# A change to a kernel

A Trainium2 kernel in raw Bass. Each change is traced through the code before it is run; then its result is given, and at the end why.

## The inputs

From the reference program:

~~~python
kernel_name = 'mk_audio_tower_d1_tok_audfeat768_r4_b19ad9'
~~~

The reference program's inputs, by name, type and shape:

~~~text
x: float32 [32, 125, 192]
L0_tok_w: float32 [192, 1]
L0_tok_b: float32 [1]
L0_attn_w_qkv: float32 [576, 192]
L0_attn_b_qkv: float32 [576]
L0_attn_w_proj: float32 [192, 192]
L0_attn_b_proj: float32 [192]
L0_attn_sw_qkv: float32 [576]
L0_attn_sw_proj: float32 [192]
L0_attn_s_a1: float32 [1]
L0_attn_s_attn: float32 [1]
L0_attn_s_a2: float32 [1]
L0_attn_s_a3: float32 [1]
L0_ffn_scale: float32 [192]
L0_ffn_gate_w: float32 [16, 192]
L0_ffn_gate_b: float32 [16]
L0_ffn_w1: float32 [16, 192, 384]
L0_ffn_b1: float32 [16, 384]
L0_ffn_w2: float32 [16, 192, 192]
L0_ffn_b2: float32 [16, 192]
~~~

## The kernel

This version passes the check below. Parts that the changes do not touch are left out, as marked.

~~~python
from contextlib import ExitStack
import numpy as np
import concourse.bass as bass
from concourse import mybir
ALU = mybir.AluOpType
ACT = mybir.ActivationFunctionType
AX = mybir.AxisListType.X
F32 = mybir.dt.float32
F16 = mybir.dt.float16
BF16 = mybir.dt.bfloat16
I8 = mybir.dt.int8
I16 = mybir.dt.int16
I32 = mybir.dt.int32
U16 = mybir.dt.uint16
B, N, C = 32, 125, 192
KEEP = 88
H, DH = 12, 16
E, FF = 16, 192
T = B * KEEP
TT = T // 128
NQ = B // 4
NT = 3 * NQ
MAIN = 96
TAIL = 32
HC = 3
CA, CB = 128, C - 128
STEP = 256
TOPK = 4
REGION = T
NBLK = E * REGION // STEP
ROWS = 128 * NT
FILL = 1024
NFILL = -(-(NBLK + 1) * STEP // FILL)
NS = T * TOPK // STEP + E - 1
UNROLL = 8
ROW = 2 * C + 16
OUTSIDE = 65536
XS = 16.0
WS = 64.0
LN_EPS = 1e-5
C0 = 0.35815147
SPREAD = 112
G7 = 7.0 / (1.0 + float(np.exp(-1.702 * 7.0)))
TINY = 2.0 ** -60
NEG = -3.0e38
POS = 3.0e38
RATIO_M = float(np.float32((4.0 / 3.0) * (1.0 - 2.0 ** -9) * (1.0 + 2.0 ** -20))) * 2.0 ** 112
def audio_tower(nc, x, tok_w, tok_b, w_qkv, b_qkv, w_proj, b_proj, sw_qkv, sw_proj, s_a1, s_attn,
                s_a2, s_a3, ffn_scale, gate_w, gate_b, w1, b1, w2, b2, out):
    ctx = ExitStack()
    with ctx:
        def sb(name, shape, dt):
            return ctx.enter_context(nc.sbuf_tensor(name, shape, dt))
        def pb(name, shape, dt):
            return ctx.enter_context(nc.psum_tensor(name, shape, dt))
        def sem(name):
            return ctx.enter_context(nc.semaphore(name))
        out_rows = out.rearrange("b n c -> (b n) c")
        region = nc.dram_tensor("region", (NFILL * FILL // STEP, STEP, ROW), I16, kind="Internal").ap()
        region_rows = region.rearrange("k p c -> (k p) c")
        y_dram = nc.dram_tensor("expert_rows", (ROWS * TOPK, C), F32, kind="Internal").ap()
# ... lines 62 to 64 left out
        def carve(shape, dt, size):
            count = int(np.prod(shape)) * size
            words = (count + 3) // 4
            view = arena[:, used[0]:used[0] + words].bitcast(dt) if dt != F32 else arena[:, used[0]:used[0] + words]
            used[0] += words
            if len(shape) == 2:
                return view.rearrange("p (a b) -> p a b", a=shape[0])
            if len(shape) == 3:
                return view.rearrange("p (a b c) -> p a b c", a=shape[0], b=shape[1])
            return view
# ... lines 75 to 113 left out
        WA = sb("WA", [128, 768 + C], F16)
        WD = sb("WD", [128, 768 + C], F16)
# ... lines 116 to 177 left out
        dest = [sb(f"dest{i}", [128, 2], I32) for i in range(8)]
        rk = [sb(f"rk{i}", [128, 2], F32) for i in range(2)]
        rkj = [sb(f"rkj{i}", [128, 2, 4], F32) for i in range(2)]
        extra = sb("extra", [128, 3 * E], F32)
        stb = sb("stb", [128, NT, 6], F32)
        best = sb("best", [128, 3, 8], F32)
        keep4 = sb("keep4", [128, 3, 8], F32)
        keyv = sb("keyv", [128, 3, E], F32)
        slots = [sb(f"slots{i}", [128, 3, TOPK], I32) for i in range(3)]
        newton = sb("newton", [128, 2, 3], F32)
        first_slot = sb("first_slot", [128, E], F16)
        W4 = sb("W4", [128, NT, TOPK], F32)
        wsum = sb("wsum", [128, NT], F32)
        wrec = sb("wrec", [128, NT], F32)
        idt = sb("idt", [128, NT], F32)
        lowi = sb("lowi", [128, 128], F16)
        ones_h = sb("ones_h", [128, 128], F16)
        valid = sb("valid", [128, 3], F32)
        bad = sb("bad", [128, 3], F32)
        pcol = sb("pcol", [128, 4], F32)
        ebase = sb("ebase", [128, E], F32)
        eidx = sb("eidx", [128, E], F32)
        ones_e = sb("ones_e", [128, E], F32)
        cnt = sb("cnt", [128, E], F32)
        nbi = sb("nbi", [128, 2, E], I32)
        nbf = sb("nbf", [128, E], F32)
        ends = [sb(f"ends{i}", [128, 2 * E], F32) for i in range(2)]
        ejunk = sb("ejunk", [128, 3, E], F32)
        tv = sb("tv", [128, 12], F32)
        tdiag = sb("tdiag", [128, 2, 64], F16)
        tabi = sb("tabi", [128, 2, 80], I32)
        own = sb("own", [128, 64, 2], F32)
        packf = sb("packf", [128, 16, 4], F32)
        packh = sb("packh", [128, 16], F32)
        packi = sb("packi", [128, 8, 2], I32)
        packw = sb("packw", [128, 10], I32)
        digits = sb("digits", [128, 4], F32)
        pS = pb("pS", [128, 4, 512], F32)
        pP = pb("pP", [128, 2, 1024], BF16)
        pO = pb("pO", [128, 512], F32)
        pX = pb("pX", [128, 512], F32)
        proj_ps = pP[:, 1, 512:896].bitcast(F32)
        s_all = pS[:, :, 0:HC * KEEP]
        u_all = S_u[:, :, :].rearrange("p (j c) m -> p j (c m)", j=4)
        xsel_ps = [pS[:, 2 * i:2 * i + 2, :].rearrange("p b (t c) -> p (b t) c", t=2)[:, 0:3, 0:C] for i in range(2)]
        bc_ps = [pO[:, 0:4 * N].rearrange("p (b n) -> p b n", b=4), pX[:, 0:4 * N].rearrange("p (b n) -> p b n", b=4)]
        wT_ps = [pP[:, i, :].bitcast(F16) for i in range(2)]
        wpT_ps = pS[:, 3, :].bitcast(BF16)[:, 0:HC * C].rearrange("p (c n) -> p c n", c=HC)
        xT_ps = pX[:, 0:C].bitcast(F16).rearrange("p (k n) -> p k n", k=3)
        v_ps = pX[0:MAIN, 0:2 * C].rearrange("p (b c) -> p b c", b=2)
        first_ps = [pX] + [pS[:, j, :] for j in range(4)] + [pO]
        v_first = [bank[0:MAIN, 0:2 * C].rearrange("p (b c) -> p b c", b=2) for bank in (pX, pS[:, 0, :])]
        rT_ps = [pX[:, 0:C * m].bitcast(F16).rearrange("p (k n) -> p k n", k=3) for m in (2, 1)]
        expert_ps = pX[:, 0:3 * E].rearrange("p (i e) -> p i e", i=3)
        cnt_ps = pP[:, 0, :].bitcast(F32)[:, 0:E]
        tab_ps = pP[:, 1, :].bitcast(F32)[:, 0:2 * 64].rearrange("p (v t) -> p v t", v=2)
        hidG = [pS[:, i, 0:STEP] for i in range(2)]
        hidL = [pS[:, 2 + i, 0:STEP] for i in range(2)]
        hidC = [pP[:, i, :].bitcast(F32)[:, 0:STEP] for i in range(2)]
        y_ps = pX[:, 0:2 * C].rearrange("p (j c) -> p j c", j=2)
        tp_ps = pO[:, 0:3 * STEP // 2].bitcast(F16).rearrange("p (k n) -> p k n", k=3)
        names = """tok_loaded small_loaded pads_zeroed nat_loaded nat8 nat_wide zeroed wt_ps wt_done consts
            iota_ready masks_ready
            scored score_ready diag_ready bcast tied ranked picked gathered evac_x stat_a stat_b var1 root1
            norm1 high1 low1 pool_steps xT_tail xr_filled xr_drained qk_cast v_8 v_cast
            scores_ready u_ready max_ready w_ready g_ready rho_ready pow_ready sq_ready e_ready
            sum_ready sum1_ready ln_ready y_ready ratio_ready rb_ready p_ready pT_ready pTs_ready o_ready
            o8_ready oq_ready proj_ready pr_a pr_b resid stats2
            dve_chain root2 var2 ssq2 base_ready norm2 high2 low2 tT_drained ter_copied coeffs
            spread log_ready root_ready
            stage_scaled bias_scaled stage_high stage_low extra_loaded extra_scaled extra_high extra_low extra_zero
            rows_zeroed route_consts masked gsub_ready exp_ready slots_ready
            counted tabs_spread table_cols tabs_ready own_ready weights_ready
            tp_filled tp_drained h_ready l_done gs_ready a_ready hi_ready lo_ready lot_ready ave_ready te_copied mm2_done y_out dest_ready
            tails_zeroed rk_done combined out_stored""".split()
        s = {n: sem(n) for n in names}
        row_sent = [sem(f"row_sent{i}") for i in range(3)]
        step_loaded = [sem(f"step_loaded{i}") for i in range(4)]
        y_sent = [sem(f"y_sent{i}") for i in range(4)]
        y_loaded = [sem(f"y_loaded{i}") for i in range(NQ)]
        x_loaded = [sem(f"x_loaded{i}") for i in range(4)]
        stage_loaded = [sem(f"stage_loaded{i}") for i in range(2)]
        K_UQ, K_X, K_IX, K_GB, K_C, K_NB2, K_KK, K_CO, K_TINY = range(9)
        def k(col):
            return kf[:, col:col + 1]
        def low_halves(eng, pairs, full, done):
            eng.tensor_tensor(pairs[:, :, C:256], full[:, :, CA:C], pairs[:, :, CA:C], ALU.subtract).then_inc(done, 1)
            eng.tensor_tensor(pairs[:, :, 256:384], full[:, :, 0:CA], pairs[:, :, 0:CA], ALU.subtract).then_inc(done, 1)
        LAST = NT + 6
        def quad_at(st, phase):
            q = (st - phase) // 3
            return q if (st - phase) % 3 == 0 and 0 <= q < NQ else None
        COEFFS, NORM, TURN, GATE, RANK, SEND = 5, 6, 7, 7, 8, 9
        TAILQ = NQ - 2
        def fill_order():
            order = []
            for st in range(LAST):
                i, nxt = st % 3, st // 3 + 1 < NQ
                if nxt:
                    order += [(st, "qk", 1)] if i == 1 else [(st, "v", 0)] if i == 2 else [(st, "x", 0), (st, "x", 1)]
                    order += [(st, "qk", 2), (st, "qk", 3)] if i == 1 else []
                if nxt and i != 1:
                    order += [(st, "x", 2)] if i == 0 else [(st, "v", 1)]
                if quad_at(st, RANK) is not None:
                    order += [("rank", quad_at(st, RANK))]
                if quad_at(st, TURN) is not None:
                    order += [("rows", quad_at(st, TURN), m) for m in range(2)]
                if nxt and i == 1:
                    order += [(st, "qk", 4)]
                if quad_at(st, GATE) is not None:
                    order += [("gate", quad_at(st, GATE))]
                if nxt and i < 2:
                    order += [(st, "qk", 5 * i)]
            return {name: 11 + n for n, name in enumerate(order)}
        FILLS = fill_order()
        def fill(*name):
            return FILLS[name]
        def sends(st):
            return SENDS[st]
        SENDS, queue = [], []
        for st in range(LAST):
            if st <= NT and quad_at(st, SEND) is not None:
                queue += [(quad_at(st, SEND), n) for n in range(3 * TOPK)]
            if st > NT and quad_at(st, RANK) is not None:
                queue += [(quad_at(st, RANK), n) for n in range(3 * TOPK)]
            room = 5 if st == NT else len(queue) if st > NT else (1, 4, 7)[st % 3]
            SENDS.append(queue[:room])
            del queue[:room]
        def tile_slots(eng, slot):
            for st in range(LAST):
                slot(st, st, st // 3)
        COLUMNS = ((0, FF, 0), (FF + CA, 2 * FF, FF), (FF, FF + CA, 2 * CA))
        def step_slots(eng, begin, slot):
            last = NS // UNROLL
            for st in range(2 * UNROLL):
                if st % UNROLL == 0:
                    begin(st // UNROLL)
                slot(st, st, st // UNROLL)
            with eng.Fori(2, last) as it:
                begin(it)
                for u in range(UNROLL):
                    slot(2 * UNROLL + u, it * UNROLL + u, it)
            for st in range(UNROLL * last, NS + 7):
                if st % UNROLL == 0:
                    begin(st // UNROLL)
                slot(st, st, st // UNROLL)
        ROUTE_CONSTS = 38
        def active(st, lag):
            return lag <= st < NS + lag
        block = ctx.enter_context(nc.Block())
        @block.sync
        def _(sp):
            def small(dst, src):
                sp.dma_start(dst, src, allow_slow_non_contiguous=True).then_inc(s["small_loaded"], 16)
            sp.dma_start(wtok[:, :], tok_w.rearrange("c o -> (o c)").partition_broadcast(N)).then_inc(s["tok_loaded"], 16)
            for g in range(4):
                for lo, hi in ((0, SPREAD), (SPREAD, N)):
                    sp.dma_start(x_in[lo:hi, 8 * g:8 * g + 8, :],
                                 x[8 * g:8 * g + 8, lo:hi].rearrange("b n c -> n b c")).then_inc(x_loaded[g], 16)
            for col, v in enumerate((tok_b, s_a1, s_attn, s_a2, s_a3)):
                small(sc[:, col:col + 1], v.partition_broadcast(128))
            sp.dma_start(w_nat, w_qkv.rearrange("(j p) c -> p j c", p=MAIN)).then_inc(s["nat_loaded"], 16)
            sp.dma_start(wp_nat, w_proj.rearrange("(j p) c -> p j c", p=MAIN)).then_inc(s["nat_loaded"], 16)
            small(sw_n[:, 0:6], sw_qkv.rearrange("(j p) -> p j", p=MAIN))
            small(sw_n[:, 6:8], sw_proj.rearrange("(j p) -> p j", p=MAIN))
            small(vA[:, :], sw_qkv[2 * C:3 * C].partition_broadcast(128))
            small(vB[:, :], b_qkv[2 * C:3 * C].partition_broadcast(128))
            small(pA[:, :], sw_proj.partition_broadcast(128))
            small(pB[:, :], b_proj.partition_broadcast(128))
            small(fs[0:CA, 0:1], ffn_scale[0:CA].unsqueeze(1))
            for p in (0, 64):
                small(fs[p:p + CB, 1:2], ffn_scale[CA:C].unsqueeze(1))
            sp.wait_ge(s["pads_zeroed"], 2)
            for j in range(4):
                for dst, src in ((qkA, sw_qkv), (qkB, b_qkv)):
                    small(dst[32 * j:32 * j + DH, :],
                          src[0:2 * C].rearrange("(c j d) -> j d c", j=4, d=DH)[j])
            sp.wait_ge(s["extra_zero"], 1)
            gT = gate_w.rearrange("e c -> c e")
            for dst, src in ((extra[:, 0:E], gT[0:CA]), (extra[0:CB, E:2 * E], gT[CA:C]),
                             (extra[64:64 + CB, E:2 * E], gT[CA:C]),
                             (extra[64:65, 2 * E:3 * E], gate_b.partition_broadcast(1)),
                             (extra[96:97, 2 * E:3 * E], gate_b.partition_broadcast(1))):
                sp.dma_start(dst, src, allow_slow_non_contiguous=True).then_inc(s["extra_loaded"], 16)
            def load_pair(r, e):
                st, two = stage_in[r], bass.ds(e, 2)
                loads = [(st[:, :, 0:384], w1[two, 0:CA, :]), (st[:, :, 768:960], w2[two, 0:CA, :])]
                for p in (0, 64):
                    loads += [(st[p:p + CB, :, 384:768], w1[two, CA:C, :]), (st[p:p + CB, :, 960:1152], w2[two, CA:C, :])]
                for dst, src in loads:
                    sp.dma_start(dst, src.rearrange("e k f -> k e f")).then_inc(stage_loaded[r], 16)
                for p in (64, 96):
                    sp.dma_start(st[p:p + 1, :, 1152:1536], b1[two, :].unsqueeze(0)).then_inc(stage_loaded[r], 16)
                    sp.dma_start(st[p:p + 1, :, 1536:1728], b2[two, :].unsqueeze(0)).then_inc(stage_loaded[r], 16)
            sp.wait_ge(s["zeroed"], 8)
            def fill_rows(f):
                sp.dma_start(region_rows[FILL * f:FILL * f + FILL].rearrange("(p j) c -> p j c", p=128),
                             zrow[:, 0:ROW].unsqueeze(1).broadcast_to([128, FILL // 128, ROW])).then_inc(s["rows_zeroed"], 16)
            zwide = zrow[:, 0:2 * C].bitcast(F32).unsqueeze(1)
            y_rows = y_dram.rearrange("(q i p r) c -> i q p r c", i=3, p=128, r=TOPK)
            for dst in [y_rows[i, :, KEEP:MAIN] for i in range(3)] + [y_rows[2, :, MAIN + KEEP - 2 * TAIL:128]]:
                sp.dma_start(dst.rearrange("q p r c -> q (p r) c"),
                             zwide[0:NQ].broadcast_to([NQ, 8 * TOPK, C])).then_inc(s["rows_zeroed"], 16)
            for m in range(2):
                load_pair(m, 2 * m)
            sp.wait_ge(s["route_consts"], ROUTE_CONSTS)
            for m in range(2, E // 2 + 1):
                for f in range(*((0, 24) if m == 2 else (24, 34) if m == 3 else (34, NFILL) if m == 4 else (0, 0))):
                    fill_rows(f)
                if m < E // 2:
                    sp.wait_ge(s["stage_low"], 12 * (m - 1))
                    load_pair(m % 2, 2 * m)
            for r in range(3):
                sp.wait_ge(row_sent[r], 16 * 12 * len(range(r, NQ, 3)))
            sp.wait_ge(s["tabs_ready"], 1)
            def load_step(st, p, it):
                b = st % 4
                if st >= NS:
                    return
                k = sp.value_load(tabi[0:1, 1, bass.ds(p + 8, 1)], min_val=0, max_val=NBLK)
                if st >= 4:
                    sp.wait_ge(s["tp_filled"], p - 3)
                    sp.wait_ge(s["dest_ready"], p - 3)
                sp.dma_start(xb[b], region[bass.ds(k, 1)].rearrange("o (j p) c -> p (o j) c", p=128)).then_inc(step_loaded[b], 16)
            step_slots(sp, lambda it: None, load_step)
            for b in range(4):
                sp.wait_ge(y_sent[b], 32 * ((NS + 3 - b) // 4))
            for n in range(NT):
                sp.dma_start(ybuf[n], y_tiles[n]).then_inc(y_loaded[n // 3], 16)
            sp.wait_ge(s["out_stored"], 16 * 3 * NQ)
        @block.gpsimd
        def _(pool):
            pool.memset(qkA[:, :], 0.0).then_inc(s["pads_zeroed"], 1)
            pool.memset(qkB[:, :], 0.0).then_inc(s["pads_zeroed"], 1)
            pool.memset(extra[:, :], 0.0).then_inc(s["extra_zero"], 1)
            for t in (idf, idh, idb):
                pool.memset(t[:, :], 0.0).then_inc(s["iota_ready"], 1)
            pool.memset(ones[:, :], 1.0).then_inc(s["iota_ready"], 1)
            pool.memset(lower[:, :], 1.0).then_inc(s["iota_ready"], 1)
            pool.wait_ge(s["iota_ready"], 5)
            for t in (idf, idh, idb):
                pool.affine_select(out=t[:, :], in_=t[:, :], compare_op=ALU.not_equal, fill=1.0, base=0,
                                   pattern=[[-1, 128]], channel_multiplier=1).then_inc(s["masks_ready"], 1)
            pool.affine_select(out=lower[:, :], in_=lower[:, :], compare_op=ALU.is_gt, fill=0.0, base=0,
                               pattern=[[-1, N]], channel_multiplier=1).then_inc(s["masks_ready"], 1)
            pool.iota(iota[:, :], [[1, MAIN]], base=0, channel_multiplier=0,
                      allow_small_or_imprecise_dtypes=True).then_inc(s["masks_ready"], 1)
            for t in (WA[:, :], WD[:, :], zrow[:, :], stage_in[0][:, :, 1152:1728], stage_in[1][:, :, 1152:1728], vq[0][:, :, :, :], vq[1][:, :, :, :], wp_wide):
                pool.memset(t, 0.0).then_inc(s["zeroed"], 1)
            def low_extra():
                pool.wait_ge(s["extra_high"], 3)
                for done, (dst, a, b) in enumerate(((gws[:, 1, :], extra[:, 0:E], gws[:, 0, :]),
                                                    (gws[0:CB, 3, :], extra[0:CB, E:2 * E], gws[0:CB, 2, :]),
                                                    (gws[96:128, 3, :], extra[96:128, 2 * E:3 * E], gws[96:128, 3, :]))):
                    pool.wait_ge(s["extra_low"], done)
                    pool.tensor_tensor(dst, a, b, ALU.subtract).then_inc(s["extra_low"], 1)
            def low_pair(m, e, r, first, issued):
                st, two = stage_in[r], bass.ds(e, 2)
                pool.wait_ge(s["stage_high"], m * 8 + 8)
                parts = [(slice(0, 128), 0, w1s, a, b - a, to) for a, b, to in COLUMNS]
                parts += [(slice(0, CB), 2, w1s, 384 + a, b - a, to) for a, b, to in COLUMNS]
                parts += [(slice(0, 128), 0, w2s, 768, C, 0), (slice(0, CB), 2, w2s, 960, C, 0)]
                parts += [(slice(96, 128), 3, w1s, 1152 + a, b - a, to) for a, b, to in COLUMNS]
                parts += [(slice(96, 128), 3, w2s, 1536, C, 0)]
                for done, (rows, kind, ws, at, width, to) in enumerate(parts):
                    if done or not first:
                        pool.wait_ge(s["stage_low"], m * 12 + done)
                    if done == 8:
                        for ring, count in enumerate(issued):
                            if count:
                                pool.wait_ge(row_sent[ring], 16 * count)
                    pool.tensor_tensor(ws[rows, min(kind + 1, 3), two, to:to + width], st[rows, :, at:at + width],
                                       ws[rows, kind, two, to:to + width], ALU.subtract).then_inc(s["stage_low"], 1)
                pool.wait_ge(s["stage_low"], m * 12 + 12)
            def pick_tokens(g):
                if g >= 2:
                    pool.wait_ge(s["gathered"], g - 1)
                for j in range(4):
                    b = 4 * g + j
                    pool.wait_ge(s["ranked"], b + 1)
                    pool.tensor_scalar(pick[g % 2][:, j, :], iota[:, :], rank[:, b:b + 1], None,
                                       ALU.is_equal).then_inc(s["picked"], 1)
            pool.memset(lowi[:, :], 1.0).then_inc(s["route_consts"], 1)
            pool.memset(ones_h[:, :], 1.0).then_inc(s["route_consts"], 1)
            pool.memset(ones_e[:, :], 1.0).then_inc(s["route_consts"], 1)
            pool.memset(keep4[:, :, 4:8], NEG).then_inc(s["route_consts"], 1)
            pool.iota(idt[:, :], [[128, NT]], base=0, channel_multiplier=1,
                      allow_small_or_imprecise_dtypes=True).then_inc(s["route_consts"], 1)
            pool.iota(pcol[:, 0:4], [[0, 4]], base=0, channel_multiplier=1,
                      allow_small_or_imprecise_dtypes=True).then_inc(s["route_consts"], 1)
            pool.iota(ebase[:, :], [[REGION, E]], base=0, channel_multiplier=0,
                      allow_small_or_imprecise_dtypes=True).then_inc(s["route_consts"], 1)
            pool.iota(eidx[:, :], [[1, E]], base=1, channel_multiplier=0,
                      allow_small_or_imprecise_dtypes=True).then_inc(s["route_consts"], 1)
            pool.iota(first_slot[:, :], [[REGION // 128, E]], base=0, channel_multiplier=0,
                      allow_small_or_imprecise_dtypes=True).then_inc(s["route_consts"], 1)
            pool.wait_ge(s["route_consts"], 9)
            for t in [tEr] + tEb + avE:
                pool.memset(t[64:128, :], 0.0).then_inc(s["route_consts"], 1)
            pool.wait_ge(s["route_consts"], 18)
            pool.affine_select(out=lowi[:, :], in_=lowi[:, :], compare_op=ALU.is_ge, fill=0.0, base=0,
                               pattern=[[1, 128]], channel_multiplier=-1).then_inc(s["route_consts"], 1)
            routed = [18]
            for t, v in [(buf, XS) for buf in [tEr] + tEb] + [(buf, XS * WS) for buf in avE]:
                for row in (64, 96):
                    routed[0] += 1
                    pool.wait_ge(s["route_consts"], routed[0])
                    pool.memset(t[row:row + 1, :], v).then_inc(s["route_consts"], 1)
            pool.wait_ge(s["route_consts"], ROUTE_CONSTS - 1)
            pool.memset(zrow[:, 2 * C + 8:ROW].bitcast(F32), float(OUTSIDE // TOPK)).then_inc(s["route_consts"], 1)
            pool.wait_ge(s["route_consts"], ROUTE_CONSTS)
            pool.wait_ge(s["zeroed"], 8)
            pool.wait_ge(s["masks_ready"], 5)
            pool.wait_ge(s["score_ready"], 1)
            for g in range(NQ + 3):
                if g < NQ:
                    if g >= 4:
                        pool.wait_ge(s["bcast"], g - 3)
                    pool.tensor_tensor(diag[g % 4], idf[0:N, 0:N].unsqueeze(1).broadcast_to([N, 4, N]),
                                       scoreb[:, 4 * g:4 * g + 4].unsqueeze(2).broadcast_to([N, 4, N]),
                                       ALU.mult).then_inc(s["diag_ready"], 1)
                if g >= 3:
                    pick_tokens(g - 3)
                if g == 4:
                    low_extra()
                    pool.wait_ge(s["extra_low"], 3)
            def low_x(q):
                pool.wait_ge(s["norm1"], 3 * q + 3)
                pool.wait_ge(s["high1"], q + 1)
                low_halves(pool, xw, xn, s["low1"])
            def settled():
                pool.sem_inc(s["pool_steps"], 1)
            def cast_qk(st, r, c):
                pool.wait_ge(s["xr_drained"], fill(st if c else st - 1, "qk", c) + 1)
                settled()
                pool.tensor_copy((qT, kT)[c // HC][r][:, c % HC, :], qk8[:, c, :]).then_inc(s["qk_cast"], 1)
            def low_rows(q):
                pool.wait_ge(s["high2"], q + 1)
                low_halves(pool, rows[q % 3], tn, s["low2"])
            def send_row(q, n):
                i, m = n // TOPK, n % TOPK
                pool.wait_ge(s["slots_ready"], q + 1)
                pool.wait_ge(s["low2"], 2 * q + 2)
                pool.indirect_dma_start(region_rows, bass.IndirectOffsetOnAxis(ap=slots[q % 3][:, i, m:m + 1], axis=0),
                                        rows[q % 3][:, i, :].bitcast(I16), None, bounds_check=E * REGION - 1,
                                        oob_is_err=False).then_inc(row_sent[q % 3], 16)
            def cast_v(q, r, h):
                pool.wait_ge(s["v_8"], 2 * q + (h + 1))
                settled()
                for b in range(2):
                    pool.tensor_copy(vq[r][:, 2 * h + b, :, 0:DH],
                                     v8[0:MAIN, 2 * h + b, :].rearrange("p (h d) -> p h d", d=DH)).then_inc(s["v_cast"], 1)
            low_x(0)
            low_x(1)
            def slot(st, n, q):
                i, rn = st % 3, (st // 3 + 1) % 2
                pending = list(sends(st))
                if quad_at(st, TURN) is not None and quad_at(st, TURN) < TAILQ:
                    low_rows(quad_at(st, TURN))
                if st == NT:
                    for q_, n_ in pending[:2]:
                        send_row(q_, n_)
                    del pending[:2]
                if 2 <= st <= NT + 1:
                    pool.wait_ge(s["o8_ready"], n - 1)
                    if st >= 3:
                        pool.wait_ge(s["proj_ready"], n - 2)
                    settled()
                    pool.tensor_copy(oq[:, :], o8[:, :]).then_inc(s["oq_ready"], 1)
                if i == 0 and st < NT:
                    low_pair(q, q * 2, st // 3 % 2, st == 0,
                             [sum(q_ % 3 == ring for t in range(st) for q_, _ in sends(t)) for ring in range(3)])
                if pending and pending[0] == (0, 0):
                    pool.wait_ge(s["rows_zeroed"], 16 * NFILL + 64)
                if st // 3 + 1 < NQ:
                    if i == 1:
                        for c in range(2 * HC):
                            cast_qk(st, rn, c)
                            if pending:
                                send_row(*pending.pop(0))
                    if i == 2:
                        cast_v(q + 1, rn, 0)
                        cast_v(q + 1, rn, 1)
                if i == 2 and st // 3 + 2 < NQ:
                    low_x(q + 2)
                for q_, n_ in pending:
                    send_row(q_, n_)
            tile_slots(pool, slot)
            for r in range(3):
                pool.wait_ge(row_sent[r], 16 * 12 * len(range(r, NQ, 3)))
            for buf in act_f:
                pool.memset(buf[CB:128, 1, :], 0.0).then_inc(s["tails_zeroed"], 1)
            def send_rows(st, p, it):
                b = (st - 7) % 4
                if active(st, 7):
                    pool.wait_ge(s["y_out"], p - 6)
                    pool.wait_ge(s["dest_ready"], p - 6)
                    settled()
                    for j in range(2):
                        pool.indirect_dma_start(y_dram, bass.IndirectOffsetOnAxis(ap=dest[(st - 7) % 8][:, j:j + 1], axis=0),
                                                ysb[b][:, j, :], None, bounds_check=ROWS * TOPK - 1,
                                                oob_is_err=False).then_inc(y_sent[b], 16)
            step_slots(pool, lambda it: None, send_rows)
        @block.scalar
        def _(act):
            act.wait_ge(s["zeroed"], 8)
            act.wait_ge(s["nat8"], 8)
            act.activation(w_wide[:, :, 0:C], w_i8, ACT.Copy).then_inc(s["nat_wide"], 1)
            act.activation(w_wide[:, :, C:256], w_i8[:, :, CA:C], ACT.Copy).then_inc(s["nat_wide"], 1)
            for j in range(2):
                act.activation(wp_wide[:, j, :, 0:DH], wp_i8[:, j, :].rearrange("p (h d) -> p h d", d=DH),
                               ACT.Copy).then_inc(s["nat_wide"], 1)
            act.wait_ge(s["wt_ps"], 3)
            for dst, src in ((WA, wT_ps[0]), (WD, wT_ps[1])):
                act.activation(dst[:, 0:768].rearrange("p (g d) -> p g d", d=32)[:, :, 0:DH],
                               src[:, 0:2 * C].rearrange("p (g d) -> p g d", d=DH), ACT.Copy).then_inc(s["wt_done"], 1)
                act.activation(dst[:, 768:768 + C], src[:, 2 * C:3 * C], ACT.Copy).then_inc(s["wt_done"], 1)
            act.activation(WpT[:, :, :], wpT_ps, ACT.Copy).then_inc(s["wt_done"], 1)
            def high_extra():
                act.wait_ge(s["extra_scaled"], 1)
                for dst, src in ((gws[:, 0, :], extra[:, 0:E]), (gws[:, 2, :], extra[:, E:2 * E]),
                                 (gws[64:128, 3, :], extra[64:128, 2 * E:3 * E])):
                    act.activation(dst, src, ACT.Copy).then_inc(s["extra_high"], 1)
            def scale_bias(loaded, r):
                st = stage_in[r]
                act.wait_ge(stage_loaded[r], loaded)
                act.activation(st[64:128, :, 1152:1344], st[64:128, :, 1152:1344], ACT.Copy, scale=WS)
                act.activation(st[64:128, :, 1536:1728], st[64:128, :, 1536:1728], ACT.Copy, scale=WS)
                act.activation(st[64:128, :, 1344:1536], st[64:128, :, 1344:1536], ACT.Identity, scale=WS,
                               bias=one_ws[64:128, :]).then_inc(s["bias_scaled"], 1)
                act.activation(st[:, :, 768:1152], st[:, :, 768:1152], ACT.Copy, scale=WS)
            def scale_w1(r):
                st = stage_in[r]
                for h in range(2):
                    act.activation(st[:, :, 384 * h:384 * h + 384], st[:, :, 384 * h:384 * h + 384], ACT.Identity,
                                   scale=fs[:, h:h + 1]).then_inc(s["stage_scaled"], 1)
            def high_bias(m, e, r):
                act.wait_ge(s["bias_scaled"], m + 1)
                for a, b, to in COLUMNS:
                    act.activation(w1s[64:128, 3, bass.ds(e, 2), to:to + b - a], stage_in[r][64:128, :, 1152 + a:1152 + b],
                                   ACT.Copy).then_inc(s["stage_high"], 1)
                act.activation(w2s[64:128, 3, bass.ds(e, 2), :], stage_in[r][64:128, :, 1536:1728],
                               ACT.Copy).then_inc(s["stage_high"], 1)
                act.wait_ge(s["stage_scaled"], m * 2 + 2)
                act.activation(w2s[:, 0:4:2, bass.ds(e, 2), :].rearrange("p k e f -> p e k f"),
                               stage_in[r][:, :, 768:1152].rearrange("p e (k f) -> p e k f", k=2),
                               ACT.Copy).then_inc(s["stage_high"], 1)
            def high_w1(e, r):
                for a, b, to in COLUMNS:
                    act.activation(w1s[:, 0:4:2, bass.ds(e, 2), to:to + b - a].rearrange("p k e f -> p e k f"),
                                   stage_in[r][:, :, 0:768].rearrange("p e (k f) -> p e k f", k=2)[:, :, :, a:b],
                                   ACT.Copy).then_inc(s["stage_high"], 1)
            for q in range(NQ):
                act.wait_ge(s["gathered"], q + 1)
                act.activation(xsel[:, 3 * q:3 * q + 3, :], xsel_ps[q % 2], ACT.Copy).then_inc(s["evac_x"], 1)
                if q == 0:
                    high_extra()
                if q == 1:
                    act.wait_ge(s["consts"], 1)
                    scale_bias(160, 0)
                    scale_w1(0)
                if q == 2:
                    high_bias(0, 0, 0)
                    high_w1(0, 0)
            act.wait_ge(s["var1"], 1)
            act.activation(rs[:, 1, :], rs[:, 0, :], ACT.Sqrt).then_inc(s["root1"], 1)
            def high_x(q):
                act.wait_ge(s["norm1"], 3 * q + 3)
                act.activation(xw[:, :, 0:C], xn[:, :, :], ACT.Copy).then_inc(s["high1"], 1)
            def quant_qk(q, c, at, bank=pX):
                act.wait_ge(s["xr_filled"], at + 1)
                if c == 0:
                    act.wait_ge(s["qk_cast"], 6 * q)
                act.activation(qk8[:, c, :], bank[:, 0:384], ACT.Identity, scale=qkA[:, c:c + 1],
                               bias=qkB[:, c:c + 1]).then_inc(s["xr_drained"], 1)
            def quant_scores(n):
                act.wait_ge(s["scores_ready"], n + 1)
                act.activation(u_all, s_all, ACT.Identity, scale=k(K_UQ)).then_inc(s["u_ready"], 1)
            def high_rows(q):
                act.wait_ge(s["norm2"], 3 * q + 3)
                if q >= 3:
                    act.wait_ge(row_sent[q % 3], 16 * 12 * (q // 3))
                act.activation(rows[q % 3][:, :, 0:C], tn[:, :, :], ACT.Copy).then_inc(s["high2"], 1)
            def last_rows(q):
                act.wait_ge(s["tT_drained"], 2 * q + 2)
                if q >= 1:
                    act.wait_ge(s["xr_filled"], fill("gate", q - 1) + 1)
                act.activation(tEr[0:CB, :], xTr[0:CB, 2, :], ACT.Copy).then_inc(s["ter_copied"], 1)
            def row_log(q):
                act.wait_ge(s["spread"], q + 1)
                act.activation(rs[:, 5, 3 * q:3 * q + 3], rs[:, 4, 3 * q:3 * q + 3], ACT.Ln).then_inc(s["log_ready"], 1)
            def row_root(q):
                act.wait_ge(s["log_ready"], q + 1)
                act.activation(rs[:, 5, 3 * q:3 * q + 3], rs[:, 5, 3 * q:3 * q + 3], ACT.Exp,
                               scale=-0.5).then_inc(s["root_ready"], 1)
            def exp_gates(q):
                act.wait_ge(s["gsub_ready"], q + 1)
                act.activation(gates[q][:, :, :], gates[q][:, :, :], ACT.Exp, scale=1.0 / (XS * WS)).then_inc(s["exp_ready"], 1)
            def base_rows(n):
                act.activation(xsel[:, n, :], xsel[:, n, :], ACT.Identity, scale=rs[:, 1, n:n + 1],
                               bias=rs[:, 0, n:n + 1]).then_inc(s["base_ready"], 1)
            act.wait_ge(s["consts"], 1)
            high_x(0)
            for c in range(6):
                quant_qk(0, c, 3 + c, first_ps[c])
            high_x(1)
            quant_scores(0)
            def slot(st, n, q):
                i, nxt = st % 3, st // 3 + 1 < NQ
                if st < NT:
                    act.wait_ge(s["w_ready"], n + 1)
                    act.wait_ge(s["pow_ready"], n)
# ... lines 690 to 802 left out
        def _(dve):
            chain = [0]
            def link(ins):
                chain[0] += 1
                ins.then_inc(s["dve_chain"], 1)
                dve.wait_ge(s["dve_chain"], chain[0])
# ... lines 809 to 877 left out
            def stats_x(q):
                dve.wait_ge(s["evac_x"], q + 1)
                for i in range(3):
                    n = 3 * q + i
                    if n >= 3:
                        dve.wait_ge(s["stat_b"], n - 2)
                    dve.bn_stats(st6[:, i, :], xsel[:, n, :]).then_inc(s["stat_a"], 1)
                for i in range(3):
                    n = 3 * q + i
                    dve.wait_ge(s["stat_a"], n + 1)
                    dve.bn_aggr(mv[:, n, :], st6[:, i, :]).then_inc(s["stat_b"], 1)
# ... lines 889 to 914 left out
            def norm_x(q):
                for i in range(3):
                    if i == 0:
                        dve.wait_ge(s["low1"], 2 * q)
                    dve.tensor_scalar(xn[:, i, :], xsel[:, 3 * q + i, :], mv[:, 3 * q + i, 0:1],
                                      rs[:, 3, bass.ds(3 * q + i, 1)], ALU.subtract, ALU.mult).then_inc(s["norm1"], 1)
            def evac_xT(i, at):
                dve.wait_ge(s["xr_filled"], at + 1)
                dve.tensor_copy(xT[:, :, 3 * MAIN + TAIL * i:3 * MAIN + TAIL * (i + 1)], xT_ps[:, :, MAIN:128]).then_inc(s["xT_tail"], 1)
                dve.tensor_copy(xT[:, :, MAIN * i:MAIN * i + MAIN], xT_ps[:, :, 0:MAIN]).then_inc(s["xr_drained"], 1)
            def scale_v(q, h, at, bank=v_ps):
                dve.wait_ge(s["xr_filled"], at + 1)
                dve.wait_ge(s["v_8"], 2 * q + h)
                dve.tensor_tensor(vacc[0:MAIN], bank, vA[0:MAIN, :].unsqueeze(1).broadcast_to([MAIN, 2, C]),
                                  ALU.mult).then_inc(s["xr_drained"], 1)
            def quant_v(q, h, at):
                dve.wait_ge(s["xr_drained"], at + 1)
                if q:
                    dve.wait_ge(s["v_cast"], 4 * q + (2 * h - 2))
                dve.tensor_tensor(v8[0:MAIN, 2 * h:2 * h + 2, :], vacc[0:MAIN],
                                  vB[0:MAIN, :].unsqueeze(1).broadcast_to([MAIN, 2, C]), ALU.add).then_inc(s["v_8"], 1)
# ... lines 936 to 950 left out
            def row_coeffs(q):
                dve.wait_ge(s["stats2"], 3 * q + 3)
                for n in range(3 * q, 3 * q + 3):
                    ins = dve.bn_aggr(mv2[:, n, :], stb[:, n, :])
                link(ins)
                dve.tensor_scalar(rs[:, 4, 3 * q:3 * q + 3], mv2[:, 3 * q:3 * q + 3, 1], 1.0 + LN_EPS, LN_EPS * LN_EPS,
                                  ALU.mult, ALU.add).then_inc(s["spread"], 1)
            def norm_rows(q):
                cols = slice(3 * q, 3 * q + 3)
                dve.wait_ge(s["root_ready"], q + 1)
                link(dve.tensor_tensor(newton[:, 0, :], rs[:, 5, cols], rs[:, 5, cols], ALU.mult))
                link(dve.scalar_tensor_tensor(newton[:, 1, :], newton[:, 0, :], -0.5 * XS, rs[:, 4, cols], ALU.mult, ALU.mult))
                link(dve.scalar_tensor_tensor(rs[:, 5, cols], newton[:, 1, :], 1.5 * XS, rs[:, 5, cols], ALU.add, ALU.mult))
                dve.wait_ge(s["low2"], 2 * q)
                for i in range(3):
                    n = 3 * q + i
                    dve.tensor_scalar(tn[:, i, :], xsel[:, n, :], mv2[:, n, 0:1], rs[:, 5, n:n + 1], ALU.subtract,
                                      ALU.mult).then_inc(s["norm2"], 1)
            def low_tail(q):
                dve.wait_ge(s["high2"], q + 1)
                low_halves(dve, rows[q % 3], tn, s["low2"])
            def evac_rT(q, m):
                dve.wait_ge(s["xr_filled"], fill("rows", q, m) + 1)
                if q >= 1:
                    dve.wait_ge(s["ter_copied"], q)
                dst = xTr[:, :, 0:256] if m == 0 else xTr[:, :, 256:384]
                dve.tensor_copy(dst, rT_ps[m]).then_inc(s["xr_drained"], 1)
                if m == 1:
                    dve.wait_ge(s["xr_drained"], fill("rows", q, m) + 1)
                    dve.sem_inc(s["tT_drained"], 2)
# ... lines 981 to 1013 left out
            def order_experts(q):
                tiles = range(3 * q, 3 * q + 3)
                dve.wait_ge(s["masked"], q + 1)
                link(dve.tensor_tensor(ekey[:, 3 * q:3 * q + 3, :], masks[:, 3 * q:3 * q + 3, :],
                                       eidx[:, :].unsqueeze(1).broadcast_to([128, 3, E]), ALU.mult))
                for n in tiles:
                    ins = dve.max(order8[:, n, :], ekey[:, n, :])
                link(ins)
            def weigh(q):
                tiles = range(3 * q, 3 * q + 3)
                for i, n in enumerate(tiles):
                    ins = dve.tensor_tensor(hits[:, TOPK * i:TOPK * i + TOPK, :], ekey[:, n:n + 1, :].broadcast_to([128, TOPK, E]),
                                            order8[:, n, 0:TOPK].unsqueeze(2).broadcast_to([128, TOPK, E]), ALU.is_equal)
                link(ins)
                dve.wait_ge(s["exp_ready"], q + 1)
                for i in range(3):
                    ins = dve.tensor_tensor(hits[:, TOPK * i:TOPK * i + TOPK, :], hits[:, TOPK * i:TOPK * i + TOPK, :],
                                            gates[q][:, i:i + 1, :].broadcast_to([128, TOPK, E]), ALU.mult)
                link(ins)
                link(dve.tensor_reduce(W4[:, 3 * q:3 * q + 3, :].rearrange("p n r -> p (n r)"), hits[:, :, :], AX, ALU.add))
            def base_coeffs():
                dve.tensor_scalar(rs[:, 0, :], mv2[:, :, 1], LN_EPS, None, ALU.add).then_inc(s["var2"], 1)
                dve.wait_ge(s["root2"], 1)
                link(dve.reciprocal(rs[:, 2, :], rs[:, 1, :]))
                link(dve.scalar_tensor_tensor(rs[:, 0, :], mv2[:, :, 0], -1.0, rs[:, 2, :], ALU.mult, ALU.mult))
                dve.tensor_scalar(rs[:, 1, :], rs[:, 2, :], 1.0, None, ALU.add).then_inc(s["coeffs"], 1)
# ... lines 1040 to 1230 left out
            for q in range(NQ):
                for m in range(TOPK):
                    for i in range(3):
                        n = 3 * q + i
                        if m == 0:
                            dve.wait_ge(y_loaded[q], 48)
                        else:
                            dve.wait_ge(s["combined"], TOPK * 3 * q + 3 * m - 2 + i)
                        dve.scalar_tensor_tensor(xsel[:, n, :], ybuf[n][:, C * m:C * m + C], W4[:, n, m:m + 1], xsel[:, n, :],
                                                 ALU.mult, ALU.add).then_inc(s["combined"], 1)
        @block.tensor
        def _(pe):
            pe.wait_ge(s["masks_ready"], 5)
            def gather(g):
                pe.wait_ge(s["picked"], 4 * g + 4)
                if g >= 2:
                    pe.wait_ge(s["evac_x"], g - 1)
                for i in range(3):
                    pe.matmul(xsel_ps[g % 2][0:MAIN, i, :], pick[g % 2][:, i, :], x_in[:, 4 * g + i, :],
                              start=True, stop=True)
                    ins = pe.matmul(xsel_ps[g % 2][MAIN:128, i, :], pick[g % 2][:, 3, TAIL * i:TAIL * i + TAIL],
                                    x_in[:, 4 * g + 3, :], start=True, stop=True)
                ins.then_inc(s["gathered"], 1)
# ... lines 1254 to 1279 left out
            def transpose_x(i, at):
                pe.wait_ge(s["xr_drained"], at)
                src = xw[:, i, :]
                pe.transpose(xT_ps[:, 0, :], src[:, 0:CA], idh[:, :])
                pe.transpose(xT_ps[:, 1, :], src[:, 256:384], idh[:, :])
                pe.transpose(xT_ps[:, 2, :], src[:, CA:CA + 128], idh[:, :]).then_inc(s["xr_filled"], 1)
            def project_qk(q, c, at, bank=pX):
                pe.wait_ge(s["xr_drained"], at)
                pe.wait_ge(s["xT_tail"], 3 * q + 3)
                for kind, W in enumerate((WA, WA, WD)):
                    ins = pe.matmul(bank[:, 0:384], W[:, 128 * c:128 * c + 128], xT[:, kind, :],
                                    start=kind == 0, stop=kind == 2)
                ins.then_inc(s["xr_filled"], 1)
            def project_v(q, h, at, bank=v_ps):
                pe.wait_ge(s["xr_drained"], at)
                for b in range(2):
                    i = 2 * h + b
                    for kind, W in enumerate((WA, WA, WD)):
                        ins = pe.matmul(bank[:, b, :], xT[:, kind, MAIN * i:MAIN * i + MAIN], W[:, 768:768 + C], start=kind == 0, stop=kind == 2)
                ins.then_inc(s["xr_filled"], 1)
            def scores(n, Q, i, r):
                pe.wait_ge(s["qk_cast"], 6 * Q + 6)
                pe.wait_ge(s["u_ready"], n)
                for c in range(HC):
                    for rows, at, m, b in ((slice(0, MAIN), MAIN * i, MAIN, i),
                                           (slice(MAIN, 128), 3 * MAIN + TAIL * i, TAIL, 3)):
                        for j in range(4):
                            blk = slice(32 * j, 32 * j + 32)
                            ins = pe.matmul(pS[rows, j, KEEP * c:KEEP * c + KEEP], qT[r][blk, c, at:at + m],
                                            kT[r][blk, c, MAIN * b:MAIN * b + KEEP], start=True, stop=True)
                ins.then_inc(s["scores_ready"], 1)
# ... lines 1311 to 1320 left out
            def turn_rows(q, m):
                pe.wait_ge(s["low2"], 2 * q + 2)
                pe.wait_ge(s["xr_drained"], fill("rows", q, m))
                for i in ((0, 1), (2,))[m]:
                    src, cols = rows[q % 3][:, i, :], slice(128 * (i % 2), 128 * (i % 2) + 128)
                    for kind, lo in enumerate((0, 2 * CA, CA)):
                        ins = pe.transpose(rT_ps[m][:, kind, cols], src[:, lo:lo + 128], idh[:, :])
                ins.then_inc(s["xr_filled"], 1)
# ... lines 1329 to 1342 left out
                def times(n):
                    return masks[:, n:n + 1, :].broadcast_to([128, 3, E])
# ... lines 1345 to 1354 left out
            def count_rows():
                pe.wait_ge(s["pTs_ready"], 2 * NT)
                pe.matmul(cnt_ps, ones_h[:, :], first_slot[:, :], start=True, stop=False)
                for n in range(NT):
                    ins = pe.matmul(cnt_ps, ones_h[:, :], masks[:, n, :], start=False, stop=n == NT - 1)
                ins.then_inc(s["counted"], 1)
            def slot(st, n, q):
# ... lines 1362 to 1366 left out
                if st < NT - 1:
                    Q = q if (st + 1) % 3 else q + 1
# ... lines 1369 to 1400 left out
                if 2 <= st <= NT + 1:
                    pe.wait_ge(s["oq_ready"], n - 1)
                    if st >= 3:
                        pe.wait_ge(s["pr_a"], n - 2)
                    pe.wait_ge(s["pTs_ready"], 2 * n if st <= NT else 2 * NT)
                    for c in range(HC):
                        ins = pe.matmul(proj_ps, oq[:, 128 * c:128 * c + 128], WpT[:, c, :],
                                        start=c == 0, stop=c == HC - 1)
                    ins.then_inc(s["proj_ready"], 1)
                if 1 <= st <= NT:
                    ip, rp = (st - 1) % 3, ((st - 1) // 3) % 2
                    pe.wait_ge(s["pTs_ready"], 2 * n)
                    qp = q if st % 3 else q - 1
                    pe.wait_ge(s["v_cast"], 4 * qp + 4)
                    if st >= 2:
# ... lines 1416 to 1431 left out
            pe.wait_ge(s["pr_a"], NT)
            pe.wait_ge(s["xr_drained"], 11 + len(FILLS))
            pe.wait_ge(s["table_cols"], 1)
            pe.matmul(tab_ps, ones_h[:, :], tdiag[:, :, :], start=True, stop=True).then_inc(s["tabs_spread"], 1)
# ... lines 1436 to 1439 left out
            def load_experts(it):
                _, values = nc.values_load_multi_w_load_instructions(
                    packw[0:1, bass.ds(it, 2)], [mybir.EngineType.PE],
                    skip_runtime_bounds_check_because="each of the eight fields of four bits is cut out before it is used")
                words[:] = values
            def expert(u, lag):
                word, field = (words[1], u - lag) if u >= lag else (words[0], u - lag + UNROLL)
                return (word >> (4 * field)) & (E - 1)
            def products(st, p, it):
# ... lines 1449 to 1488 left out
_INS = ['x', 'L0_tok_w', 'L0_tok_b', 'L0_attn_w_qkv', 'L0_attn_b_qkv', 'L0_attn_w_proj', 'L0_attn_b_proj',
        'L0_attn_sw_qkv', 'L0_attn_sw_proj', 'L0_attn_s_a1', 'L0_attn_s_attn', 'L0_attn_s_a2', 'L0_attn_s_a3',
        'L0_ffn_scale', 'L0_ffn_gate_w', 'L0_ffn_gate_b', 'L0_ffn_w1', 'L0_ffn_b1', 'L0_ffn_w2', 'L0_ffn_b2']
_OUTS = [((B, KEEP, C), 'float32')]
def kernel(**inputs):
# ... lines 1494 to 1499 left out
    for name in _INS:
        a = _np.ascontiguousarray(inputs[name])
        arrays[f"in_{name}_dram"] = a
        args.append(nc.dram_tensor(f"in_{name}_dram", a.shape, _mybir.dt.from_np(a.dtype), kind="ExternalInput").ap())
    for i, (shape, dtype) in enumerate(_OUTS):
        dt = _mybir.dt.from_np(_np.dtype(dtype))
        args.append(nc.dram_tensor(f"out_{i}_dram", shape, dt, kind="ExternalOutput").ap())
    audio_tower(nc, *args)
    r = _run(nc, [arrays], core_ids=[0])
    got = tuple(r.results[0][f"out_{i}_dram"] for i in range(len(_OUTS)))
    return got[0]
~~~

## The check

Each version is built for the chip and then run in the instruction-level simulator with its race detector on. The run must end, and the outputs must be finite and agree with the reference within bounds. A version can fail by a data race, a semaphore race, a deadlock, NaN or inf, wrong values, a read of memory that it has not written, or a refusal by the build. The simulator fills memory that was never written with NaN and refuses most reads of bytes that still belong to an earlier tile.

## Change 1, to the kernel above

~~~diff
--- before.py
+++ after.py
@@ -300,7 +300,7 @@
                 queue += [(quad_at(st, SEND), n) for n in range(3 * TOPK)]
             if st > NT and quad_at(st, RANK) is not None:
                 queue += [(quad_at(st, RANK), n) for n in range(3 * TOPK)]
-            room = 5 if st == NT else len(queue) if st > NT else (1, 4, 7)[st % 3]
+            room = 5 if st == NT else len(queue) if st > NT else (3, 3, 6)[st % 3]
             SENDS.append(queue[:room])
             del queue[:room]
         def tile_slots(eng, slot):
@@ -532,12 +532,16 @@
             def slot(st, n, q):
                 i, rn = st % 3, (st // 3 + 1) % 2
                 pending = list(sends(st))
+                def send(count):
+                    for q_, n_ in pending[:count]:
+                        send_row(q_, n_)
+                    del pending[:count]
+                if pending and pending[0] == (0, 0):
+                    pool.wait_ge(s["rows_zeroed"], 16 * NFILL + 64)
                 if quad_at(st, TURN) is not None and quad_at(st, TURN) < TAILQ:
                     low_rows(quad_at(st, TURN))
-                if st == NT:
-                    for q_, n_ in pending[:2]:
-                        send_row(q_, n_)
-                    del pending[:2]
+                if st <= NT:
+                    send((3, 0, 3)[i] if st < NT else 2)
                 if 2 <= st <= NT + 1:
                     pool.wait_ge(s["o8_ready"], n - 1)
                     if st >= 3:
@@ -546,22 +550,21 @@
                     pool.tensor_copy(oq[:, :], o8[:, :]).then_inc(s["oq_ready"], 1)
                 if i == 0 and st < NT:
                     low_pair(q, q * 2, st // 3 % 2, st == 0,
-                             [sum(q_ % 3 == ring for t in range(st) for q_, _ in sends(t)) for ring in range(3)])
-                if pending and pending[0] == (0, 0):
-                    pool.wait_ge(s["rows_zeroed"], 16 * NFILL + 64)
+                             [sum(q_ % 3 == ring for t in range(st + 1) for q_, _ in sends(t)) for ring in range(3)])
                 if st // 3 + 1 < NQ:
                     if i == 1:
                         for c in range(2 * HC):
                             cast_qk(st, rn, c)
-                            if pending:
-                                send_row(*pending.pop(0))
+                            if 1 <= c <= 3:
+                                send(1)
                     if i == 2:
+                        send(1)
                         cast_v(q + 1, rn, 0)
                         cast_v(q + 1, rn, 1)
+                        send(1)
                 if i == 2 and st // 3 + 2 < NQ:
                     low_x(q + 2)
-                for q_, n_ in pending:
-                    send_row(q_, n_)
+                send(len(pending))
             tile_slots(pool, slot)
             for r in range(3):
                 pool.wait_ge(row_sent[r], 16 * 12 * len(range(r, NQ, 3)))
~~~

### Trace

1. The diff, hunk by hunk.
   - `room`: the per-slot quota for `st < NT` goes from (1, 4, 7) to (3, 3, 6). This moves which slot of `SENDS` holds each indirect DMA, and so touches `slots`, `rows`, `region` and `row_sent`.
   - Head of the Pool `slot`: a closure `send(count)`, the `rows_zeroed` wait moved to the top, and up to three sends issued before the `oq` copy.
   - `low_pair`'s `issued` list: `range(st)` becomes `range(st + 1)`.
   - The `i == 1` branch sends after c = 1, 2, 3. The `i == 2` branch sends around `cast_v`. The closing loop becomes `send(len(pending))`.
   No buffer, shape or semaphore is added.

2. The schedule by hand. NQ = 8, NT = 24, LAST = 30. With SEND = 9, quads 0 to 5 enter the queue at st = 9, 12, 15, 18, 21, 24. For st > NT, RANK = 8 brings quad 6 in at 26 and quad 7 at 29.
   New quotas: st 9 gets (0,0..2), st 10 gets (0,3..5), st 11 gets (0,6..11). 3 + 3 + 6 = 12, so each quad empties before the next one enters. Quad 4: 3 at 21, 3 at 22, 6 at 23.
   At 24 the room is 5, at 25 the remaining 7 go, then 12 at 26 and 12 at 29. The total is 96, which is 12 per quad. SP's wait on `row_sent`, `16 * 12 * len(range(r, NQ, 3))`, keeps its values of 576, 576 and 384.

3. Is each entry of `pending` sent exactly once? `send` iterates over the copy `pending[:count]` and then deletes that prefix; the closure mutates the list and does not rebind it.
   - st 9: 3 at the head, nothing left.
   - st 10: 0 at the head, one after each of c = 1, 2, 3, nothing left.
   - st 11: 3 at the head, 1 before the casts, 1 after, 1 at the end.
   - st 22: `st // 3 + 1 < NQ` is 8 < 8, false, so the final `send` issues all 3.
   - st 23: 3 at the head, 3 at the end.
   - st 24: 2, then 3, as before.
   - st 25 to 29: the head does not run, and the end sends everything.
   None is lost or doubled.

4. The `rows_zeroed` wait. It needs 16 * 45 + 64 = 784, with NFILL = ceil(177 * 256 / 1024) = 45. `pending[0] == (0, 0)` holds only at st 9, before `send(3)`, so every row send still follows the zero fill.
   Can the earlier position deadlock? It now stands before `low_pair(3)` at st 9. SP issues fills 0 to 23 at m = 2, 24 to 33 at m = 3 and 34 to 44 at m = 4.
   The wait in front of the last group is `stage_low` >= 24 (m = 3), met by the Pool's `low_pair` at st 0 and st 3. The m = 4 wait for 36 comes after the fills. No cycle exists.

5. `send_row` at the head of st 9: `slots_ready` >= 1 and `low2` >= 2.
   `low2` for quad 0 comes from the Pool's own `low_rows(0)` at st 7, the two halves giving 2. For quads 0 to 5, `low_rows` runs at st 7 + 3q and the head send at 9 + 3q.
   `slots_ready` comes from the vector engine in code left out (find_slots). Could the Pool now block in front of the `oq` copy that the vector engine needs in order to reach find_slots?
   The chain would be: the tensor engine's projection at st 9 waits `oq_ready` >= 8, which the Pool's copy at st 9 supplies, and `pr_a` may wait for that projection.
   The passing version already contains this very order at st 24. It issues (5,0) and (5,1) ahead of the `oq` copy with quad 5 ranked at st 23, and quad 0 is ranked at st 8: the same distance, 8 + 3q against 9 + 3q. There find_slots therefore completes without the `oq` copy of the slot.
   Slot 9 differs in having x, v and qk refills. Those need `low_x`, which ran in the Pool's previous slots (`low_x(q + 2)` at i == 2), so nothing printed ties them to Pool slot 9. The placement of find_slots inside a regular vector slot is not printed, so this remains the open point.

6. `low_pair`'s wait: `pool.wait_ge(row_sent[ring], 16 * count)` at done == 8. Does `st + 1` ask for something not yet issued? `low_pair` runs only at i == 0 and st < 24, where the quota is 3 and the head has sent all 3.
   - st 9: ring 0 count 3, wait 48, issued 3.
   - st 12: ring 0 192, ring 1 48, issued 12 and 3.
   - st 21: ring 0 24 sends, ring 1 15, ring 2 12, all issued.
   The count equals all sends issued up to that point, so no later increment can help meet the wait. The Trainium skill warns that two DMAs sharing a semaphore can fill each other's counts; a full total escapes that. Leaving `range(st)` would have waited on a partial total with more in flight; the diff avoids it.

7. Other readers of `row_sent`. ACT `high_rows(q)` for q >= 3 waits `16 * 12 * (q // 3)`. At q = 3 that is 192 on ring 0, exactly the twelve sends of quad 0, done at st 11. The thirteenth increment belongs to quad 3, whose send needs `low2` >= 8, which needs `high2` >= 4, which follows this wait. Ordered.
   NORM = 6 suggests `high_rows(3)` near st 15, and quad 0's sends end at st 11 as before. Nothing was pushed later.

8. Reuse of `rows` and `slots`. `low_rows(q)` waits `high2` >= q + 1, and `high_rows` has waited for the ring's earlier DMAs, so no write reaches `rows[q % 3]` while a send reads it. `slots[q % 3]` is rewritten in unseen code. Each quad's last sends stay at st 11 + 3q, so no rewrite gains a new neighbour later in the schedule.

9. Outstanding DMAs on the Pool queue. Before: 1 + 4 + 7 = 12 between two `low_pair` waits. After: 3 + 6 + 3 = 12 (st 10, 11, 12). After st 21 fewer remain unwaited than before. The descriptor load does not grow.

10. Neighbours on the Pool. `cast_qk` reads `qk8` and writes `qT`/`kT`; `cast_v` reads `v8`; `low_x` touches `xw` and `xn`; the `oq` copy touches `oq`. None shares bytes with `rows`, `slots` or `region`. Each cast keeps its own wait and `settled()`. The sends added around them carry waits already passed by st 10 or 11, so they can only delay the casts. Delay alone breaks no semaphore, since each consumer waits on a count.

11. Weighing. The counts match everywhere: 12 sends per quad, `issued` equal to the sends issued, 784 for the fills. The riskiest new access is the head send at st 9 + 3q, which waits `slots_ready` before the `oq` copy. The earlier `if st == NT` block already used that order for quad 5, which closes it as far as the printed lines allow. The remaining risk is a deadlock if find_slots sits differently in regular slots. The forecast is a pass.

Verdict before the run: it passes the check (chance of passing: 88 in 100).

### Result

The version passed the check. It also gave the right result on a Trainium2 chip.

## Why change 1 passed

A near version failed with a data race:

~~~text
RaceCondition: Serialization hazard (Pool instruction with Q7 core 6 reading SBUF partitions 96-111 then Pool instruction with Q7 core 0 reading SBUF partitions 96-111): the earlier instruction completes at semaphore $214 >= 48 and engine Pool has only waited for $214 >= 0 when the current instruction issues; two Q7 cores both reading, or both writing, the same 16 SBUF partitions at the same time can corrupt data and hang the Pool engine (seen on trn2 hardware). Make the Pool engine wait for the earlier instruction's completion before it issues the current one.
Earlier instruction:
[cut]
~~~

From that version to this one:

~~~diff
--- before.py
+++ after.py
@@ -551,5 +551,5 @@
                 if i == 0 and st < NT:
                     low_pair(q, q * 2, st // 3 % 2, st == 0,
-                             [sum(q_ % 3 == ring for t in range(st) for q_, _ in sends(t)) for ring in range(3)])
+                             [sum(q_ % 3 == ring for t in range(st + 1) for q_, _ in sends(t)) for ring in range(3)])
                 if st // 3 + 1 < NQ:
                     if i == 1:
~~~

The easiest place to break is `low_pair` at st 9. `send((3, 0, 3)[i] if st < NT else 2)` has just issued three indirect DMAs on `row_sent[0]`, before `low_pair`.

The last four entries of `parts` use `slice(96, 128)`. Q7 cores of a Pool compute instruction are counted from the operand's start partition (settled fact), so core 0 reads partitions 96-111 there. The message has core 6 reading those same partitions in the earlier instruction, likely a `send_row` DMA. It also states the rule: two cores must not both read the same 16 partitions, and Pool must wait for the earlier completion.

The guard is the `done == 8` wait on `row_sent[ring]`, placed before the first such entry. With `range(st + 1)`, ring 0's count at st 9 is 3, so Pool waits for 48. With `range(st)` the count is 0 and `if count` skips the wait. That matches `$214 >= 48` needed against `>= 0` waited; `$214` is likely `row_sent[0]`.

The passing kernel could use `range(st)` because its sends of the same slot came after `low_pair`. In the other direction, `low_pair` ends by waiting for `m * 12 + 12`, so later sends follow its finished subtractions.

The trace in hindsight. The forecast was right, but on an incomplete reason: step 6 found the deciding wait without the Q7-core hazard it guards.

Step 6 is false in "would have waited on a partial total": under `range(st)`, ring 0 at st 9 has count 0 and no wait at all. A partial total appears only at st 18 (192 of 240) and st 21 (192 of 240).

Step 8 is false in "Each quad's last sends stay at st 11 + 3q": that holds for quads 0 to 4; quads 5, 6 and 7 end at st 25, 26 and 29.

Step 10 is true of the casts it names, but incomplete as a survey of neighbours: it looks for shared bytes and omits `low_pair`, where the sends create the hazard.

Step 5 is false in "Slot 9 differs in having x, v and qk refills": by `fill_order` a slot with i == 0 has x and qk refills, and the v refills come at i == 2. The step also rested on left-out lines; the passing run settles its deadlock doubt.

To carry over. When indirect DMAs move ahead of a Pool compute instruction whose operand starts at partition 96, check that the wait before it counts the sends of the same slot, even where the two write no common bytes.
